# A change to a kernel

A Trainium2 kernel in raw Bass. Each change is traced through the code before it is run; then its result is given, and at the end why.

## The inputs

From the reference program:

~~~python
kernel_name = 'mk_decoder_preln_d2_seqx_r8_99a5a8'
~~~

The reference program's inputs, by name, type and shape:

~~~text
x: float32 [4, 256, 256]
ctx_2048: float32 [4, 256, 256]
itok_BxS_13_99985: int32 [4, 256]
L0_attn_Wqkv: float32 [256, 768]
L0_attn_Wo: float32 [256, 256]
L0_ffn_Wg: float32 [16, 256]
L0_ffn_W1: float32 [16, 176, 256]
L0_ffn_W3: float32 [16, 176, 256]
L0_ffn_W2: float32 [16, 256, 176]
L0_ffn_Ws1: float32 [352, 256]
L0_ffn_Ws3: float32 [352, 256]
L0_ffn_Ws2: float32 [256, 352]
L1_attn_w_qkv: float32 [768, 256]
L1_attn_w_proj: float32 [256, 256]
L1_ffn_w_gate: float32 [1024, 256]
L1_ffn_w_up: float32 [1024, 256]
L1_ffn_w_down: float32 [256, 1024]
L1_ffn_ln_weight: float32 [1024]
~~~

## The kernel

This version passes the check below. Parts that the changes do not touch are left out, as marked.

~~~python
from contextlib import ExitStack
import numpy as np
import concourse.bass as bass
from concourse import mybir
ALU = mybir.AluOpType
ACT = mybir.ActivationFunctionType
AX = mybir.AxisListType
F32 = mybir.dt.float32
F16 = mybir.dt.float16
BF16 = mybir.dt.bfloat16
I32 = mybir.dt.int32
U32 = mybir.dt.uint32
RADD = bass.bass_isa.ReduceOp.add
RMAX = bass.bass_isa.ReduceOp.max
P = 128
B, S, D = 4, 256, 256
T = B * S
KT = D // P
JT = S // P
H, HD = 16, 16
G4 = H // 4
# ... lines 22 to 30 left out
HASH_PAIRS = HASH_TILES // 2
VOCAB = 12500
INNER = 1024
LN_EPS, RMS_EPS = 1e-5, 1e-6
ROUND = 12582912.0
FP8_MAX = 448.0
# ... lines 37 to 42 stand in the diff
MIXED = {it: (MOE_PAIRS * (it - 2), MOE_PAIRS) for it in range(2, 2 + B)}
MIXED[6] = (ALL_MOE, 2 * HASH_PAIRS)
MIXED[7] = (ALL_MOE + 2 * HASH_PAIRS, HASH_PAIRS)
MIXED[8] = (ALL_MOE + 3 * HASH_PAIRS, HASH_PAIRS)
def pair_of(n):
    return ("moe", n // MOE_PAIRS, n % MOE_PAIRS) if n < ALL_MOE else \
# ... lines 49 to 61 left out
def is_limited(it):
    return 2 <= it < 7
# ... lines 64 to 95 left out
C_ID, C_QK, C_KQ, C_COS, C_SIN, C_SELH, C_PAD = 0, P, 2 * P, 3 * P, 3 * P + 32, 3 * P + 64, 3 * P + 80
C_COLS = C_PAD + 12
def constants():
# ... lines 99 to 109 left out
    for row in (0, 16, 64, 80):
        c[row:row + 16, C_SELH:C_SELH + 16] = np.eye(16)
# ... lines 112 to 122 left out
        self.sem, self.per = sem, per
    def at(self, turn, k):
        return turn * self.per + k
def decoder(nc, x, tok, w0, wg, ctxT, w1, w3, w2, tern, lnw, const, ident16, sel0, out):
    ctx = ExitStack()
    with ctx:
        cursor = [-(-nc.sbuf_base // 32) * 32]
        def sb(name, shape, dt, at=None):
            size = int(np.prod(shape[1:])) * {F32: 4, F16: 2, BF16: 2, I32: 4}[dt]
            if at is None:
                at = cursor[0]
                cursor[0] += -(-size // 32) * 32
            t = nc.alloc_sbuf_tensor_at(name, shape, dt, offset=at)
            assert at + size <= nc.sbuf_usable_end, (name, at + size)
            return t
        def sig(name, per=1):
            return Signal(ctx.enter_context(nc.semaphore(name)), per)
        xs = sb("xs", [P, 2 * B, D], F32)
        cst = sb("cst", [P, C_COLS], F32)
        id16 = sb("id16", [P, P], F16)
        idb = sb("idb", [P, P], BF16)
        mask_qk = sb("mask_qk", [P, 4, P], BF16)
        mask_kq = sb("mask_kq", [P, 4, P], BF16)
        selh = sb("selh", [P, H, P], BF16)
        half = sb("half", [P, 11], F32)
        wt_at = cursor[0]
        w0h = sb("w0h", [P, 2080], F16)
        w0l = sb("w0l", [P, 2080], F16)
        c8 = sb("c8", [P, B, KT, D], F16)
        wt = sb("wt", [P, 3, TERN], F16, at=wt_at)
        assert cursor[0] >= wt_at + 3 * TERN * 2
        wt0 = sb("wt0", [P, TERN], F16)
        csw = sb("csw", [P, B, KT, 2], F32)
        ch = sb("ch", [P, B, KT, D], F16)
        cl = sb("cl", [P, B, KT, D], F16)
        wh = [sb(f"w{n}h", [P, W_COLS], F16) for n in (1, 3)]
        wl = [sb(f"w{n}l", [P, W_COLS], F16) for n in (1, 3)]
        w2h = sb("w2h", [P, W_COLS], F16)
        w2l = sb("w2l", [P, W_COLS], F16)
# ... lines 162 to 165 left out
        hh = sb("hh", [P, 2, 512], F16, at=stage_at + 6144)
        hl = sb("hl", [P, 2, 512], F16)
        tstage = sb("tstage", [P, TERN], F32, at=stage_at + 8192)
        absj = sb("absj", [P, 1024], BF16, at=stage_at + 16384)
        sels = sb("sels", [P, MOE_PAD], F16)
        yah = sb("yah", [P, 3, KT, S], F16)
        yal = sb("yal", [P, 3, KT, S], F16)
        qTs, kTs = zip(*[(sb(f"qT{n}", [P, H // 2, S], F16), sb(f"kT{n}", [P, H // 2, S], F16)) for n in range(2)])
        pk0 = sb("pk0", [P, 2, 2, 512], F32)
        pk1e = sb("pk1e", [P, 2, 512], F32)
        qst = sb("qst", [P, JT, H, 64], F16)
        kst = sb("kst", [P, JT, H, 64], F16)
        vts = [sb(f"vt{n}", [P, JT, H, 32], F32) for n in range(2)]
# ... lines 179 to 186 left out
        yTh = sb("yTh", [P, KT, S], F16)
        yTl = sb("yTl", [P, KT, S], F16)
        ra_at = cursor[0]
        rA = sb("rA", [P, 512], F32)
        rB = sb("rB", [P, 512], F32)
        rr_at = cursor[0]
# ... lines 193 to 201 stand in the diff
        am = sb("am", [P, 8], F32)
        sf = sb("sf", [P, 8], F32)
        ri = sb("ri", [P, 8], F32)
        sc = sb("sc", [P, 8], F32)
        sd = sb("sd", [P, 8], F32)
        cmb = sb("cmb", [P, JT, KT, 2], F32)
        qf = sb("qf", [P, JT, D], F32, at=ra_at)
        cf = sb("cf", [P, JT, D], F32, at=rr_at)
        qh = sb("qh", [P, JT, D], F16)
        qq = sb("qq", [P, JT, D], F16)
# ... lines 212 to 226 left out
        ctk = sb("ctk", [P, JT, P], F16)
        cT = sb("cT", [P, T], F16)
# ... lines 229 to 251 left out
        fqT = sb("fqT", [P, 2, 8, P], F16, at=w_at + 32768)
# ... lines 253 to 263 left out
        fyT = sb("fyT", [P, 2, KT, S], F16, at=w_at + 45376)
        cd = sb("cd", [P, E1, KT, D], F32, at=w_at + 55616)
        ps = ctx.enter_context(nc.psum_tensor("ps", [P, 8, 512], F32))
        def bank16(n, dt=F16):
            return ps[:, n, :].bitcast(dt)
        ident = cst[:, C_ID:C_ID + P]
        def slice_of(q):
            n, part = (2, q - 2) if 2 <= q < 2 + B else (q % 2, q // 2 if q < 2 else q // 2 - B // 2)
            cols = slice(part * W_SLICE, (part + 1) * W_SLICE)
# ... lines 273 to 312 left out
        qk_hi = sig("qk_hi", 2)
        v_ok = sig("v_ok", 2)
        qk_st = sig("qk_st", 2)
        st_T = sig("st_T", 4)
        st_a = sig("st_a", 2)
# ... lines 318 to 324 stand in the diff
        s_exp = sig("s_exp", 6)
        p_ok = sig("p_ok", 12)
        pm_ok = sig("pm_ok", 12)
        av_ok = sig("av_ok", 4)
        oT_ok = sig("oT_ok", 2)
# ... lines 330 to 382 left out
        for it in range(ITS):
# ... lines 384 to 393 left out
        for it in range(ITS):
# ... lines 395 to 398 left out
        for it in range(ITS):
# ... lines 400 to 402 left out
        for it in range(ITS - 1):
# ... lines 404 to 407 left out
        def _(sp):
            sp.dma_start(xb[:, 0:1], x_v[:, 0:1]).then_inc(d_x.sem, 16)
            sp.dma_start(cst[:, :], const).then_inc(d_c.sem, 16)
            sp.dma_start(w0s[:, 0:KT * QKV], w0[:, 0:KT * QKV]).then_inc(d_wqkv.sem, 16)
            sp.dma_start(id16[:, :], ident16).then_inc(d_id.sem, 16)
            sp.dma_start(xb[:, 1:B], x_v[:, 1:B]).then_inc(d_rest.sem, 16)
            sp.dma_start(w0s[:, KT * QKV:2048], w0[:, KT * QKV:2048]).then_inc(d_w0.sem, 16)
            sp.dma_start(w0s[:, 2048:2080], wg).then_inc(d_w0.sem, 16)
# ... lines 416 to 431 stand in the diff
            with sp.Fori(0, B) as b:
                sp.wait_ge(f_add.sem, 2 * b + 2)
                sp.dma_start(out_v[:, bass.ds(b, 1)], xb[:, bass.ds(b, 1)]).then_inc(d_out.sem, 16)
            sp.wait_ge(d_out.sem, 16 * B)
        @block.gpsimd
        def _(g):
            def rsqrt_ln(kind, b):
                ln = ln_turn[kind, b]
                g.wait_ge(moments.sem, ln + 1)
                g.tensor_tensor(ve[:, ln % 2, :], mv[:, ln % 2, :, 1], half[:, 8:10], ALU.add).then_inc(veps.sem, 1)
# ... lines 442 to 445 left out
                if by_scalar(kind, b):
                    g.tensor_tensor(nsh[:, ln % 2, :], mv[:, ln % 2, :, 0], half[:, 2:4], ALU.mult)
                g.tensor_tensor(rstd[:, ln % 2, :], ve[:, ln % 2, :], half[:, 0:2], ALU.pow).then_inc(rstd_ok.sem, 1)
                if by_scalar(kind, b):
                    g.wait_ge(rstd_ok.sem, ln + 1)
                    g.tensor_tensor(nmr[:, ln % 2, :], nsh[:, ln % 2, :], rstd[:, ln % 2, :], ALU.mult).then_inc(shift_ok.sem, 1)
            def split_lo(q):
                if q == 6:
                    g.wait_ge(m_ok.sem, 2)
                g.wait_ge(wst_hi.sem, q + 1)
                _, high, low = slice_of(q)
                for a in range(0, W_SLICE, LOW_PIECE):
                    cols = slice(a, a + LOW_PIECE)
                    last = g.tensor_tensor(low[:, cols], stage[:, q % STAGES, cols], high[:, cols], ALU.subtract)
                last.then_inc(wst_lo.sem, 1)
            def limited(it, n):
                for par in range(2):
                    g.wait_ge(p_ok.sem, p_ok.at(it, 2 * n + par + 1))
                    part = pk1[n // 3][:, par, :].rearrange("p (h q) -> p h q", q=P) if n % 3 == 0 else \
                        pk0[:, n % 3 - 1, par, :].rearrange("p (h q) -> p h q", q=S)[:, :, 0:P]
                    g.affine_select(part, part, [[0, 4 if n % 3 == 0 else 2], [1, P]], ALU.is_ge, 0.0, base=0,
# ... lines 467 to 472 left out
            def ternary(n):
# ... lines 474 to 476 left out
                if n == 0:
                    g.tensor_scalar(wms[:, 0:1], wsc[:, 0:1], 1.0 / (QKV * D), 1e-5, ALU.mult, ALU.max)
                    stepped(g.tensor_scalar(wms[:, 1:2], aall[:, 2:3], 1.0 / (D * D), 1e-5, ALU.mult, ALU.max))
                else:
                    stepped(g.tensor_scalar(wms[:, n + 1:n + 2], wsc[:, 0:1], 1.0 / (INNER * D), 1e-5, ALU.mult, ALU.max))
                ks = slice(0, 2) if n == 0 else slice(n + 1, n + 2)
                g.tensor_tensor(winv[:, ks], wms[:, ks], half[:, 2:2 + ks.stop - ks.start], ALU.pow).then_inc(t_scale.sem, 1)
# ... lines 484 to 486 left out
                for a, z, k in parts:
                    last = g.tensor_scalar(w[:, a:z], w[:, a:z], winv[:, k:k + 1], ROUND, ALU.mult, ALU.add)
# ... lines 489 to 493 left out
                g.tensor_scalar(wt0[:, :] if n == 0 else wt[:, n - 1, :], w, -ROUND, 1.0, ALU.add, ALU.mult).then_inc(tern_q.sem, 1)
            def products(t, c):
# ... lines 496 to 501 left out
                g.tensor_tensor(fw[:, j, c * 512:(c + 1) * 512], fh[:, j, c * 512:(c + 1) * 512],
                                lnwb[:, c * 512:(c + 1) * 512], ALU.mult).then_inc(f_w.sem, 1)
            def inverse_root(t):
                j = t % 2
                g.wait_ge(f_sq.sem, t + 1)
                stepped(g.tensor_tensor(sse[:, j:j + 1], ssq[:, j:j + 1], half[:, 10:11], ALU.add))
                g.tensor_tensor(rms[:, j:j + 1], sse[:, j:j + 1], half[:, 0:1], ALU.pow).then_inc(f_p.sem, 1)
# ... lines 509 to 512 left out
            def low_parts(it, j):
                g.wait_ge(qk_hi.sem, qk_hi.at(it, j + 1))
                q = rr[:, j, 0:D].rearrange("p (h c) -> p h c", h=H)
                k = rr[:, j, D:2 * D].rearrange("p (h c) -> p h c", h=H)
                g.tensor_tensor(qst[:, j, :, 2 * HD:3 * HD], q, qst[:, j, :, 0:HD], ALU.subtract)
                g.tensor_tensor(kst[:, j, :, HD:2 * HD], k, kst[:, j, :, 0:HD], ALU.subtract).then_inc(qk_st.sem, 1)
            def cleared():
                g.memset(half[:, 0:2], -0.5)
                g.memset(half[:, 2:8], -1.0)
                g.memset(half[:, 8:10], LN_EPS)
                g.memset(half[:, 10:11], RMS_EPS)
# ... lines 524 to 532 stand in the diff
                    g.memset(vt[:, :, :, HD:HD + 1], 1.0).then_inc(k_pool.sem, 1)
            def context_maximum():
                g.wait_ge(c_amax.sem, 1)
                g.partition_all_reduce(cam2[:, :], cam[:, :], P, RMAX).then_inc(c_all.sem, 1)
            def context_split():
                g.wait_ge(c_hi.sem, 1)
                for b in range(B):
                    last = g.tensor_tensor(cl[:, b, :, :], cs[:, b, :, :], ch[:, b, :, :], ALU.subtract)
# ... lines 541 to 644 left out
        def _(pe):
            def turn32(src, ready, value, bank=7):
                pe.wait_ge(ready, value)
                for kt in range(KT):
                    for j in range(JT):
                        mm = pe.transpose(ps[:, bank, kt * S + j * P:kt * S + (j + 1) * P],
                                          src[:, j, kt * P:(kt + 1) * P], ident)
                mm.then_inc(fT.sem, 1)
            def awake(bank, count):
                for _ in range(count):
                    pe.matmul(ps[:, bank, :], idb[:, :], selh[:, 0:4, :], start=True, stop=True, skip_group_check=True)
            def awake_first(bank, count):
                pe.wait_ge(k_pool.sem, 1)
                for _ in range(count):
                    pe.matmul(ps[:, bank, 0:2 * P], ctk[:, 0, :], ctk[:, :, :], start=True, stop=True, skip_group_check=True)
            def turn16(src, ready, value, bank=7):
                pe.wait_ge(ready.sem, value)
                for kt in range(KT):
                    for j in range(JT):
                        mm = pe.transpose(bank16(bank)[:, kt * S + j * P:kt * S + (j + 1) * P],
# ... lines 665 to 672 left out
            def unit(n):
                first = 8 * (n // 3)
                return ([first + 2 * i for i in range(4)], P) if n % 3 == 0 else \
                       ([first + 4 * (n % 3 - 1) + 2 * i for i in range(2)], S)
            def stack(it, u):
# ... lines 678 to 686 left out
                src = (qst, kst)[u % 2]
                for pair in range(4):
                    for j in range(JT):
                        h = 8 * (u // 2) + 2 * pair
                        mm = pe.transpose(bank16(6 + u % 2)[:, pair * S + j * P:pair * S + (j + 1) * P],
                                          src[:, j, h:h + 2, :].rearrange("p h c -> p (h c)"), id16[:, :])
                mm.then_inc(st_T.sem, 1)
            def scores_max(it, n):
                if it == ITS:
                    return
                qT, kT = qTs[it % 2], kTs[it % 2]
# ... lines 698 to 703 left out
                if is_mixed(it - 1):
                    if n == 0:
                        pe.wait_ge(p_ok.sem, p_ok.at(it - 1, 12))
                    else:
                        pe.wait_ge(mx_ok.sem, mx_ok.at(it, 2 * n))
                elif n >= 3:
                    pe.wait_ge(mx_ok.sem, mx_ok.at(it, 2 * (n - 3) + 2))
# ... lines 711 to 714 left out
                tiles, width = unit(n)
                qt = 0 if n % 3 == 0 else 1
                first = max_bank(it, n)
                for par in range(2):
                    bank = ps[:, first + par, :].rearrange("p (h k) -> p h k", k=width)
                    pe.matmul(bank[:, :, width - P:width], idb[:, :], mask_qk[:, 0:len(tiles), :],
                              start=True, stop=False, skip_group_check=True)
                for i, h in enumerate(tiles):
                    for par in range(2):
                        r = 64 * par
                        mm = pe.matmul(ps[:, first + par, i * width:(i + 1) * width],
                                       qT[r:r + 48, h // 2, qt * P:(qt + 1) * P], kT[r:r + 48, h // 2, 0:width],
                                       start=False, stop=True, skip_group_check=True)
                mm.then_inc(s_max.sem, 1)
            def awake_for_output(it):
                pe.wait_ge(o_ok.sem, o_ok.at(it, 1))
                awake(1, 7)
            def awake_for_maxima(it, count):
# ... lines 733 to 750 stand in the diff
                    pe.wait_ge(f_lo.sem, f_turn["tail", B - 2] + 1)
                tiles, width = unit(n)
                kt, q0 = (1, P) if n % 3 == 0 else (0, 0)
                first = exp_bank(it, n)
                for par in range(2):
                    if is_limited(it):
                        break
                    bank = ps[:, first + par, :].rearrange("p (h q) -> p h q", q=width)
# ... lines 759 to 774 stand in the diff
                at = (grp % 2) * S
                ready = 6 * (grp // 2) + 4 + 2 * (grp % 2)
                if is_limited(it):
                    pe.wait_ge(pm_ok.sem, pm_ok.at(it - 2, ready))
                else:
# ... lines 780 to 786 left out
                for c in range(4):
                    pe.matmul(ps[32 * c:32 * c + 32, 0, at:at + S], vt[:, 0, 4 * grp + c, :],
                              pk0[:, grp % 2, c % 2, (c // 2) * S:(c // 2 + 1) * S],
                              start=True, stop=False, tile_position=(0, 32 * c), skip_group_check=True)
                for c in range(4):
                    i = 2 * (grp % 2) + c // 2
                    mm = pe.matmul(ps[32 * c:32 * c + 32, 0, at + P:at + S], vt[:, 1, 4 * grp + c, :],
                                   pk1[grp // 2][:, c % 2, i * P:(i + 1) * P],
                                   start=False, stop=True, tile_position=(0, 32 * c), skip_group_check=True)
                mm.then_inc(av_ok.sem, 1)
            def back(it, h):
# ... lines 798 to 802 left out
                for grp in range(2):
                    for j in range(JT):
                        mm = pe.transpose(ps[:, back_bank(it), grp * S + j * P:grp * S + (j + 1) * P],
                                          oTs[:, grp, j * P:(j + 1) * P], ident)
# ... lines 807 to 844 left out
            def router_turned(it):
                pe.wait_ge(ctk_ok.sem, it)
                if not is_mixed(it):
                    pe.wait_ge(mx_ok.sem, mx_ok.at(it + 1, 12))
                for j in range(JT):
                    mm = pe.transpose(bank16(0)[:, j * P:(j + 1) * P], ctk[:, j, :], id16[:, :])
# ... lines 851 to 888 left out
            def first_product(n, which, bank, ready):
                kind, b, p = pair_of(n)
                s = slot_of(kind, b)
                for par in range(tiles_of(n)):
                    for m, (a, c) in enumerate(((0, 0), (0, 1), (1, 0))):
                        for kt in range(KT):
                            w = (wh, wl)[a][which][:, kt * MOE_PAD + (2 * p + par) * P:kt * MOE_PAD + (2 * p + par + 1) * P] \
                                if kind == "moe" else (ch, cl)[a][:, p, kt, par * P:(par + 1) * P]
                            mm = pe.matmul(ps[:, bank, par * S:(par + 1) * S], w, (yah, yal)[c][:, s, kt, :],
                                           start=(m == 0 and kt == 0), stop=(m == 2 and kt == KT - 1))
                mm.then_inc(ready.sem, 1)
            def spread(n):
# ... lines 901 to 904 left out
                for par in range(tiles_of(n)):
                    mm = pe.matmul(ps[:, gate_bank(n), par * S:(par + 1) * S],
                                   sels[:, (2 * p + par) * P:(2 * p + par + 1) * P],
                                   cT[:, b * S:(b + 1) * S], start=True, stop=True)
                mm.then_inc(e_c.sem, 1)
            def down(n):
                kind, b, p = pair_of(n)
                last = tiles_of(n) - 1
                if kind == "moe":
# ... lines 914 to 916 left out
                    bank, first, final = 1, p == 0, n + 1 == pairs_upto(kind, b)
                    terms = [(hh[:, n % 2], w2h), (hh[:, n % 2], w2l), (hl[:, n % 2], w2h)]
                else:
# ... lines 920 to 922 left out
                    bank, first, final = gate_bank(n), True, True
                    terms = [(hs[:, n % 3], None)]
                for par in range(last + 1):
                    for j in range(JT):
                        for m, (inner, w) in enumerate(terms):
                            w = cd[:, p, par, :] if w is None else w[:, (2 * p + par) * D:(2 * p + par + 1) * D]
                            mm = pe.matmul(ps[:, bank, j * D:(j + 1) * D],
                                           inner[:, par * S + j * P:par * S + (j + 1) * P], w,
                                           start=(first and par == 0 and j == 0 and m == 0),
                                           stop=(final and par == last and m + 1 == len(terms)),
                                           skip_group_check=True)
# ... lines 934 to 940 left out
            def outs(it, k):
                first, count = MIXED.get(it, (0, 0))
                if k < count:
                    spread(first + k)
                if 0 < k <= count and (k < MOE_PAIRS or not is_mixture(it)):
                    down(first + k - 1)
# ... lines 947 to 970 left out
            def rounded_turned(b):
# ... lines 972 to 976 left out
                for kt in range(KT):
                    for j in range(JT):
                        mm = pe.transpose(bank16(bank)[:, kt * S + j * P:kt * S + (j + 1) * P],
                                          qh[:, j, kt * P:(kt + 1) * P], id16[:, :])
                mm.then_inc(fr_T.sem, 1)
            def inner_turned(t):
# ... lines 983 to 986 left out
                for c in range(8):
                    if c % 4 == 0:
                        pe.wait_ge(f_q.sem, f_q.at(t, c // 4 + 1))
                    mm = pe.transpose(ps[:, FFN_TURN + c // 4, (c % 4) * P:(c % 4 + 1) * P],
                                      ff[:, t % 2, c * P:(c + 1) * P], ident)
# ... lines 992 to 1265 left out
        def _(act):
            first_cols = KT * QKV
            def first_weights_high(part):
                cols = (slice(0, first_cols), slice(first_cols, 2080))[part]
                act.wait_ge((d_wqkv, d_w0)[part].sem, (16, 32)[part])
                act.activation(w0h[:, cols], w0s[:, cols], ACT.Copy).then_inc(w0_hi.sem, 1)
            def masks_made():
                act.wait_ge(d_c.sem, 16)
                act.activation(idb[:, :], ident, ACT.Copy)
                act.activation(mask_qk[:, :, :], cst[:, None, C_QK:C_QK + P].to_broadcast([P, 4, P]), ACT.Copy)
                act.activation(mask_kq[:, :, :], cst[:, None, C_KQ:C_KQ + P].to_broadcast([P, 4, P]), ACT.Copy)
                act.activation(selh[:, :, :], cst[:, C_SELH:C_SELH + H, None].to_broadcast([P, H, P]),
                               ACT.Copy).then_inc(k_const.sem, 1)
            def context_high():
                act.wait_ge(d_ctx.sem, 16)
                act.activation(ch[:, :, :, :], cs[:, :, :, :], ACT.Copy).then_inc(c_hi.sem, 1)
            def normed(kind, b):
                ln = ln_turn[kind, b]
                dst = y if kind == "head" else yr
# ... lines 1285 to 1291 left out
                for j in range(JT):
                    last = act.activation(dst[:, j, :], xs[:, 2 * (b % B) + j, :], ACT.Identity,
                                          scale=rstd[:, ln % 2, j:j + 1], bias=nmr[:, ln % 2, j:j + 1])
                last.then_inc(ya_ok.sem, 1)
            def split_hi(kind, b, dst, bank=7):
                act.wait_ge(fT.sem, f_turn[kind, b] + 1)
                act.activation(dst, ps[:, bank, :].rearrange("p (k t) -> p k t", k=KT), ACT.Copy).then_inc(f_hi.sem, 1)
            def output_high(it):
                split_hi("output", it, yTh[:, :, :])
            def rounded_rows(kind, b):
                src, dst, ready = {"head": (y, qh, hq_ok), "output": (o, qq, q_ok), "ffn": (y, qh, fr_ok)}[kind]
# ... lines 1303 to 1307 left out
                for j in range(JT):
                    last = act.activation(qf[:, j, :], src[:, j, :], ACT.Copy, scale=sc[:, j:j + 1], bias=ROUND)
                last.then_inc(r_q.sem, 1)
                act.wait_ge(r_q.sem, r_turn[kind, b] + 1)
                act.activation(dst[:, :, :], qf[:, :, :], ACT.Copy, bias=-ROUND).then_inc(ready.sem, 1)
            def quantised(kind, b, bank=7):
                act.wait_ge(q_T.sem, q_turn[kind, b] + 1)
                act.activation(yTh[:, :, :], bank16(bank)[:, 0:KT * S].rearrange("p (k t) -> p k t", k=KT),
                               ACT.Copy).then_inc(q_ev.sem, 1)
# ... lines 1317 to 1323 left out
            def stacks(it, j):
# ... lines 1325 to 1329 left out
                q = rr[:, j, 0:D].rearrange("p (h c) -> p h c", h=H)
                k = rr[:, j, D:2 * D].rearrange("p (h c) -> p h c", h=H)
                act.activation(vts[it % 2][:, j, :, 0:HD], ps[:, 7, 0:D].rearrange("p (h c) -> p h c", h=H), ACT.Copy,
                               scale=1.0 if it < B else scalh[:, it % 2, j:j + 1]).then_inc(v_ok.sem, 1)
                for slot in range(2):
                    act.activation(qst[:, j, :, slot * HD:(slot + 1) * HD], q, ACT.Copy)
                    last = act.activation(kst[:, j, :, 2 * slot * HD:(2 * slot + 1) * HD], k, ACT.Copy)
                last.then_inc(qk_hi.sem, 1)
            def turned_queries(it, u):
# ... lines 1339 to 1341 left out
                act.activation(qTs[it % 2][:, 4 * u:4 * u + 4, :], bank16(6)[:, :].rearrange("p (a t) -> p a t", a=4),
                               ACT.Copy).then_inc(st_a.sem, 1)
            def turned_keys(it, u):
                if it == ITS:
                    return
                act.wait_ge(st_T.sem, st_T.at(it, 2 * u + 2))
                act.activation(kTs[it % 2][:, 4 * u:4 * u + 4, :], bank16(7)[:, :].rearrange("p (a t) -> p a t", a=4),
                               ACT.Copy).then_inc(st_d.sem, 1)
# ... lines 1350 to 1363 stand in the diff
                    act.wait_ge(av_ok.sem, av_ok.at(it, n - 3))
                for par in range(2):
                    dst = pk1[n // 3][:, par, :] if n % 3 == 0 else pk0[:, n % 3 - 1, par, :]
                    act.activation(dst, ps[:, exp_bank(it, n) + par, :], ACT.Exp,
                                   scale=float(HD) ** -0.5).then_inc(p_ok.sem, 1)
# ... lines 1369 to 1376 left out
            def router_turned(b):
                act.wait_ge(cw_T.sem, b + 1)
                act.activation(cT[:, b * S:(b + 1) * S], bank16(0)[:, 0:S], ACT.Copy).then_inc(cw_ok.sem, 1)
            def slices(q):
# ... lines 1381 to 1384 left out
                act.activation(slice_of(q)[1], stage[:, q % STAGES, :], ACT.Copy).then_inc(wst_hi.sem, 1)
# ... lines 1386 to 1399 left out
            def inner_high(n):
# ... lines 1401 to 1404 left out
                act.activation(hh[:, n % 2, 0:w], hs[:, n % 3, 0:w], ACT.Copy).then_inc(e_hi.sem, 1)
            def sil(it, k):
                first, count = MIXED.get(it, (0, 0))
                if k and is_mixture(it):
                    inner_high(first + k - 1)
                if k < count:
                    silu_of(first + k)
# ... lines 1412 to 1414 left out
            def rounded_turned(b):
                act.wait_ge(fr_T.sem, b + 1)
                act.activation(fyT[:, b % 2, :, :], bank16(rounded_bank(b))[:, 0:KT * S].rearrange("p (k t) -> p k t", k=KT),
                               ACT.Copy).then_inc(fr_ev.sem, 1)
            def silu(t, c):
# ... lines 1420 to 1422 left out
                act.activation(fs[:, j, c * 512:(c + 1) * 512], ps[:, ffn_banks(t, c)[0], :], ACT.Silu,
                               scale=gg[:, b % 2, 0, j:j + 1]).then_inc(f_sil.sem, 1)
            def squares(t):
                j = t % 2
                act.wait_ge(f_h.sem, f_h.at(t, 2))
                act.activation(fsq[:, j, :], fh[:, j, :], ACT.Square, scale=float(INNER) ** -0.5,
                               accum_out=ssq[:, j:j + 1]).then_inc(f_sq.sem, 1)
            def rounded(t):
# ... lines 1431 to 1434 left out
                for c in range(2):
                    act.activation(ff[:, j, c * 512:(c + 1) * 512], fw[:, j, c * 512:(c + 1) * 512], ACT.Copy,
                                   scale=gd[:, j:j + 1], bias=ROUND).then_inc(f_q.sem, 1)
            def down(t):
                for c in range(2):
                    act.wait_ge(f_qT.sem, f_qT.at(t, c + 1))
                    act.activation(fqT[:, t % 2, 4 * c:4 * c + 4, :],
                                   ps[:, FFN_TURN + c, :].rearrange("p (c t) -> p c t", c=4),
                                   ACT.Copy, bias=-ROUND).then_inc(f_ev.sem, 1)
# ... lines 1444 to 1494 left out
            def phase_b0(it):
# ... lines 1496 to 1499 left out
                sil(it, 8)
                quantised("context", it)
                if it == 0:
                    slices(7)
                    slices(8)
# ... lines 1505 to 1511 stand in the diff
                    normed("head", it + 2)
                if it == 3:
                    magnitudes(1)
                sil(it, 11)
                sil(it, 12)
            def phase_b1(it):
                b = it - B
                sil(it, 7)
                rounded_rows("output", b)
                quantised("output", b, turn_bank(it))
                sil(it, 8)
                sil(it, 9)
# ... lines 1524 to 1530 stand in the diff
                experts_hi("hash", b, turn_bank(it))
                if b < 2:
                    magnitudes(b + 2)
                sil(it, 11)
                sil(it, 12)
            first_weights_high(0)
            normed("head", 0)
            first_turn(0)
            masks_made()
            first_weights_high(1)
            context_high()
            stacks(0, 0)
            stacks(0, 1)
# ... lines 1544 to 1550 stand in the diff
                phase_a(it)
                phase_b0(it)
            for it in range(B, ITS - 1):
                phase_a(it)
                phase_b1(it)
            last = ITS - 1
# ... lines 1557 to 1625 left out
        def _(dve):
# ... lines 1627 to 1631 left out
            TT, TS = dve.tensor_tensor, dve.tensor_scalar
            def to_e4m3(out16, src, e, m):
                for part in range(3):
                    link(to_e4m3_part(out16, src, e, m, part))
                return to_e4m3_part(out16, src, e, m, 3)
            def to_e4m3_part(out16, src, e, m, part):
                if part == 0:
                    return TS(e.bitcast(U32), src.bitcast(U32), 0x7F800000, None, ALU.bitwise_and)
                if part == 1:
                    return TS(m, e, FP8_LEAST, FP8_ROUND, ALU.max, ALU.mult)
                if part == 2:
                    return TT(e, src, m, ALU.add)
                return TT(out16, e, m, ALU.subtract)
# ... lines 1645 to 1655 left out
            def normalised(kind, b, dst=y, own=True):
                ln = ln_turn[kind, b]
                dve.wait_ge(rstd_ok.sem, ln + 1)
                if dst is y:
# ... lines 1660 to 1664 left out
                for j in range(JT):
                    last = TS(dst[:, j, :], tile_of(b % B, j), mv[:, ln % 2, j, 0:1], rstd[:, ln % 2, j:j + 1],
                              ALU.subtract, ALU.mult)
# ... lines 1668 to 1672 left out
            def constants_made():
                dve.wait_ge(d_c.sem, 16)
                dve.tensor_copy(gm[:, :, 4:12], cst[:, None, C_PAD:C_PAD + 8].to_broadcast([P, JT, 8]))
                dve.tensor_copy(mk[:, :, 16:20], cst[:, None, C_PAD:C_PAD + 4].to_broadcast([P, JT, 4]))
            def token_experts():
# ... lines 1678 to 1684 left out
                TT(toh[:, :, :], tge[:, :, 0:E1], tge[:, :, 1:E1 + 1], ALU.subtract).then_inc(t_ok.sem, 1)
            def first_weights_low(part):
                a, z = ((0, KT * QKV), (KT * QKV, 2080))[part]
                dve.wait_ge(w0_hi.sem, part + 1)
                TT(w0l[:, a:z], w0s[:, a:z], w0h[:, a:z], ALU.subtract).then_inc(w0_lo.sem, 1)
# ... lines 1690 to 1696 left out
            def context_scaled():
                dve.wait_ge(c_all.sem, 1)
                link(TS(cam[:, :], cam2[:, :], 1e-6, None, ALU.max))
                TS(csw[:, :, :, :].rearrange("p e k n -> p (e k n)"), cam[:, :], 1.0 / FP8_MAX, None, ALU.mult)
                link(dve.reciprocal(cri[:, :], cam[:, :]))
                link(TS(cam2[:, :], cri[:, :], FP8_MAX, None, ALU.mult))
                link(TT(blocks(cq), blocks(cs), cam2[:, :, None].to_broadcast([P, 16, P]), ALU.mult))
            def context_rounded(part):
                last = to_e4m3_part(flat(c8), flat(cq), flat(ce), flat(cm), part)
                if part < 3:
# ... lines 1707 to 1709 left out
            def split_lo(kind, b, dst, high, bank=7):
                dve.wait_ge(f_hi.sem, f_turn[kind, b] + 1)
                TT(dst, ps[:, bank, :].rearrange("p (k t) -> p k t", k=KT), high, ALU.subtract).then_inc(f_lo.sem, 1)
# ... lines 1713 to 1715 left out
            def int8(kind, b, src, scales):
# ... lines 1717 to 1721 left out
                TS(sd[:, 0:2], sf[:, 0:2], 1.0 / 127.0, None, ALU.mult)
                link(dve.reciprocal(ri[:, 0:2], sf[:, 0:2]))
                for worth, w in scales:
                    TS(worth, sd[:, 0:2], wms[:, w:w + 1], None, ALU.mult)
                TS(sc[:, 0:2], ri[:, 0:2], 127.0, None, ALU.mult).then_inc(r_sc.sem, 1)
            def low_parts(it, j):
# ... lines 1728 to 1730 left out
                q = rr[:, j, 0:D].rearrange("p (h c) -> p h c", h=H)
                k = rr[:, j, D:2 * D].rearrange("p (h c) -> p h c", h=H)
                TT(qst[:, j, :, 2 * HD:3 * HD], q, qst[:, j, :, 0:HD], ALU.subtract)
                TT(kst[:, j, :, HD:2 * HD], k, kst[:, j, :, 0:HD], ALU.subtract).then_inc(qk_st.sem, 1)
            def maximum(it, n):
                if it == ITS:
                    return
                dve.wait_ge(s_max.sem, s_max.at(it, n + 1))
# ... lines 1739 to 1754 stand in the diff
                dve.wait_ge(oo_ps.sem, oo_ps.at(it, h + 1))
                heads = ps[:, back_bank(it), :].rearrange("p (g j h c) -> p g j h c", g=2, j=JT, h=4)
                for j in range(JT):
                    last = dve.reciprocal(rc[:, j, :, :], heads[:, :, j, :, HD])
                link(last)
                for j in range(JT):
                    last = TT(o[:, j, P * h:P * h + P].rearrange("p (g h c) -> p g h c", g=2, h=4), heads[:, :, j, :, 0:HD],
                              rc[:, j, :, :, None].to_broadcast([P, 2, 4, HD]), ALU.mult)
# ... lines 1763 to 1774 left out
            def queries_keys(it, j):
# ... lines 1776 to 1778 left out
                if it < B:
                    qk = ps[:, 6, :].rearrange("p (h c) -> p h c", c=HD)
                    cosb = cst[:, None, C_COS + HD * j:C_COS + HD * (j + 1)].to_broadcast([P, 2 * H, HD])
                    TT(rA[:, :].rearrange("p (h c) -> p h c", c=HD), qk, cosb, ALU.mult)
                    pairs = lambda t: t.rearrange("p (h c two) -> p h c two", c=HD // 2, two=2)
                    for s_ in range(2):
                        sinb = cst[:, C_SIN + HD * j:C_SIN + HD * (j + 1)].rearrange("p (c two) -> p c two", two=2)[:, None, :, s_]
                        last = TT(pairs(rB[:, :])[:, :, :, s_], pairs(ps[:, 6, :])[:, :, :, 1 - s_],
                                  sinb.to_broadcast([P, 2 * H, HD // 2]), ALU.mult)
                    link(last)
                    TT(rr[:, j, :], rA[:, :], rB[:, :], ALU.add).then_inc(rope_ok.sem, 1)
                else:
                    TS(rr[:, j, :], ps[:, 6, :], scalh[:, it % 2, j:j + 1], None, ALU.mult).then_inc(rope_ok.sem, 1)
                dve.wait_ge(rope_ok.sem, rope_ok.at(it, j + 1))
            def router_scores(b):
# ... lines 1794 to 1796 left out
                TT(lgt[:, :, :], lg, lnm[:, :, None].to_broadcast([P, JT, E0]), ALU.add).then_inc(lg_d.sem, 1)
            def router_groups(b):
# ... lines 1799 to 1801 left out
                link(TT(prob[:, :, :], lex[:, :, :], lrc[:, :, None].to_broadcast([P, JT, E0]), ALU.mult))
# ... lines 1803 to 1810 left out
                link(TT(gs[:, :, :], gm[:, :, 0:4], gr[:, :, 0:4], ALU.is_gt))
                link(TS(gs1[:, :, :], gs[:, :, :], -1.0, None, ALU.add))
            def router_experts(b):
                for j in range(JT):
                    last = TT(cw[:, j, :].rearrange("p (g e) -> p g e", g=4), prob[:, j, :].rearrange("p (g e) -> p g e", g=4),
                              gs[:, j, :, None].to_broadcast([P, 4, 4]), ALU.mult)
                link(last)
                for j in range(JT):
                    last = TT(mk[:, j, 0:E0].rearrange("p (g e) -> p g e", g=4), cw[:, j, :].rearrange("p (g e) -> p g e", g=4),
                              gs1[:, j, :, None].to_broadcast([P, 4, 4]), ALU.add)
# ... lines 1821 to 1828 left out
                link(TT(cw[:, :, :], mk[:, :, 0:E0], mr[:, :, 0:E0], ALU.subtract))
                link(dve.tensor_copy(ctk[:, :, 0:E0], cw[:, :, :]))
                TT(ctk[:, :, E0:2 * E0], cw[:, :, :], ctk[:, :, 0:E0], ALU.subtract).then_inc(ctk_ok.sem, 1)
            def times_up(n):
# ... lines 1833 to 1836 left out
                TT(hs[:, n % 3, 0:w], hs[:, n % 3, 0:w], ps[:, up_bank(n), 0:w], ALU.mult).then_inc(e_hb.sem, 1)
            def times_share(n):
# ... lines 1839 to 1841 left out
                TT(hs[:, n % 3, 0:w], hs[:, n % 3, 0:w], ps[:, gate_bank(n), 0:w], ALU.mult).then_inc(e_hc.sem, 1)
            def inner_low(n):
                dve.wait_ge(e_hi.sem, n + 1)
                w = tiles_of(n) * S
                TT(hl[:, n % 2, 0:w], hs[:, n % 3, 0:w], hh[:, n % 2, 0:w], ALU.subtract).then_inc(e_lo.sem, 1)
            def own_added(n):
# ... lines 1848 to 1854 left out
                for j in range(JT):
                    last = dve.scalar_tensor_tensor(tile_of(b, j), ps[:, gate_bank(n), j * D:(j + 1) * D],
                                                    toh[:, 2 * b + j, p:p + 1], tile_of(b, j), ALU.mult, ALU.add)
                last.then_inc(e_add.sem, 1)
                dve.wait_ge(e_add.sem, turn + 1)
            def hb(it, k):
                first, count = MIXED.get(it, (0, 0))
                if k and is_mixture(it) and not (k == 8 and it < B):
                    inner_low(first + k - 1)
                if k < count:
                    times_up(first + k)
# ... lines 1866 to 1868 left out
            def own(it, k):
                first, count = MIXED.get(it, (0, 0))
                if first >= ALL_MOE and 0 < k <= count:
                    own_added(first + k - 1)
            def experts_added(b):
                dve.wait_ge(e_dn.sem, pairs_upto("moe", b))
                TT(xj(b), xj(b), ps[:, 1, :].rearrange("p (j d) -> p j d", j=JT), ALU.add).then_inc(xm_ok.sem, 1)
# ... lines 1876 to 1889 left out
            def inner(t, c):
# ... lines 1891 to 1895 left out
                dve.scalar_tensor_tensor(fh[:, j, cols], ps[:, ffn_banks(t, c)[1], :], gg[:, b % 2, 1, j:j + 1],
                                         fs[:, j, cols], ALU.mult, ALU.mult).then_inc(f_h.sem, 1)
# ... lines 1898 to 1901 left out
            def rounded(t):
# ... lines 1903 to 1905 left out
                link(TS(gb[:, one], ga[:, one], rms[:, one], 1e-5, ALU.mult, ALU.max))
                TS(gf[:, one], gb[:, one], wms[:, 4:5], 1.0 / 127.0, ALU.mult, ALU.mult)
# ... lines 1908 to 1910 left out
                TS(gd[:, one], gc[:, one], 127.0, rms[:, one], ALU.mult, ALU.mult).then_inc(f_g.sem, 1)
            def added(t):
                b, j = divmod(t, 2)
                dve.wait_ge(f_dn.sem, t + 1)
                dve.scalar_tensor_tensor(tile_of(b, j), ps[:, ffn_out_bank(t), 0:D], gf[:, j:j + 1], tile_of(b, j),
                                         ALU.mult, ALU.add).then_inc(f_add.sem, 1)
# ... lines 1917 to 1986 left out
            def phase_b0(it):
# ... lines 1988 to 2005 left out
                maximum(it + 1, 4)
                context_factors(it)
                if b:
                    router_experts(b - 1)
                hb(it, 9)
# ... lines 2011 to 2017 stand in the diff
                context_added(it)
# ... lines 2019 to 2024 stand in the diff
                hb(it, 7)
                maximum(it + 1, 2)
                hc(it, 7)
                own(it, 7)
                maximum(it + 1, 3)
# ... lines 2030 to 2033 left out
                hc(it, 8)
                own(it, 8)
                if b == 0:
                    router_experts(it - 1)
                hb(it, 9)
# ... lines 2039 to 2050 stand in the diff
                dve.wait_ge(att_ok.sem, b + 1)
                TT(xj(b), xj(b), ps[:, 6, :].rearrange("p (j d) -> p j d", j=JT), ALU.add).then_inc(x_ok.sem, 1)
                dve.wait_ge(x_ok.sem, 2 * b + 1)
            def context_quantised(b):
                dve.wait_ge(y_ok.sem, y_turn["context", b] + 1)
                if b == B - 1:
# ... lines 2057 to 2059 left out
                TS(sd[:, 0:4], sf[:, 0:4], 1.0 / FP8_MAX, None, ALU.mult)
                link(dve.reciprocal(ri[:, 0:4], sf[:, 0:4]))
                link(TS(sc[:, 0:4], ri[:, 0:4], FP8_MAX, None, ALU.mult))
                link(TT(four(cf), four(y), sc[:, 0:4, None].to_broadcast([P, 4, P]), ALU.mult))
                to_e4m3(qq[:, :, :].rearrange("p j d -> p (j d)"), cf[:, :, :].rearrange("p j d -> p (j d)"),
                        rA[:, :], rB[:, :]).then_inc(q_ok.sem, 1)
            def context_factors(b):
                for j in range(JT):
                    last = TT(cmb[:, j, :, :], sd[:, 2 * j:2 * j + 2, None].to_broadcast([P, KT, 2]), csw[:, b, :, :], ALU.mult)
                link(last)
            def context_added(b):
                dve.wait_ge(xa_ok.sem, b + 1)
                scaled = rr[:, :, :].rearrange("p j (k n c) -> p (j k n) c", k=KT, n=2)
                link(TT(scaled, ps[:, 6:8, :].rearrange("p j (k n c) -> p (j k n) c", k=KT, n=2),
                        cmb[:, :, :, :].rearrange("p j k n -> p (j k n)")[:, :, None].to_broadcast([P, 8, P]), ALU.mult))
                link(TT(xj(b), xj(b), rr[:, :, 0:D], ALU.add))
                TT(xj(b), xj(b), rr[:, :, D:2 * D], ALU.add).then_inc(x_ok.sem, 1)
# ... lines 2077 to 2080 left out
            def ternary_added(it):
                b = it - B
                dve.wait_ge(att_ok.sem, it + 1)
                for j in range(JT):
                    last = dve.scalar_tensor_tensor(tile_of(b, j), ps[:, out_bank(it), j * D:(j + 1) * D], scal[:, j:j + 1],
                                                    tile_of(b, j), ALU.mult, ALU.add)
# ... lines 2087 to 2102 left out
            maxima_low(0)
# ... lines 2104 to 2214 left out
~~~

## The check

Each version is built for the chip and then run in the instruction-level simulator with its race detector on. The run must end, and the outputs must be finite and agree with the reference within bounds. A version can fail by a data race, a semaphore race, a deadlock, NaN or inf, wrong values, a read of memory that it has not written, or a refusal by the build. The simulator fills memory that was never written with NaN and refuses most reads of bytes that still belong to an earlier tile. The race detector takes semaphore waits and drains, with what follows from them, as order. Queue order serves between TensorE's matmuls and transposes, except in the row-tile case below; on another engine it does not order a compute instruction's write after an earlier compute instruction's read, whatever the distance. It also counts as data races, when nothing orders them, two engines on one PSUM bank and 32-partition quadrant, reads included; two matmuls from different row tiles of one tiling mode into one bank and quadrant; and two Pool instructions in which different Q7 cores both read or both write the same 16 partitions, the cores being counted from each operand's start partition. A wait on an engine's compute instruction covers its earlier compute instructions. Most reads of SBUF or PSUM bytes last written under another tensor's name are refused, padding included.

## Change 1, to the kernel above

~~~diff
--- before.py
+++ after.py
@@ -37,6 +37,7 @@
 FP8_LEAST = 2.0 ** -6
 FP8_ROUND = 1.5 * 2.0 ** 20
 MASKED = -1e30
+M_UNIT = 64.0
 MAX_BANKS = (2, 4, 0)
 ITS = 2 * B
 ALL_MOE = B * MOE_PAIRS
@@ -193,9 +194,9 @@
         rr = sb("rr", [P, JT, 512], F32)
         pk1o = sb("pk1o", [P, 2, 512], F32)
         pk1 = (pk1e, pk1o)
-        nmx = sb("nmx", [P, JT, H], F32)
-        mtok = sb("mtok", [P, JT, 2, 64], BF16)
-        mT = sb("mT", [P, S], BF16)
+        nmx = sb("nmx", [P, JT, 2, H // 2], F32)
+        mh = sb("mh", [P, S], F16)
+        ml = sb("ml", [P, S], F16)
         oTs = sb("oTs", [P, 2, S], F32)
         rc = sb("rc", [P, 2, JT, 4], F32)
         o = sb("o", [P, JT, D], F32)
@@ -318,7 +319,7 @@
         st_d = sig("st_d", 2)
         s_max = sig("s_max", 6)
         mx_ok = sig("mx_ok", 12)
-        m_hi = sig("m_hi")
+        d_m = sig("d_m", 64)
         m_lo = sig("m_lo")
         m_T = sig("m_T")
         m_ok = sig("m_ok")
@@ -416,16 +417,29 @@
             sp.dma_start(cs[:, :, :, :], ctxT).then_inc(d_ctx.sem, 16)
             sp.dma_start(tki[:, :], tok).then_inc(d_sel.sem, 16)
             sp.dma_start(sels[:, :], sel0).then_inc(d_sel.sem, 16)
+            def maxima_rows(it):
+                for half, row in ((mh, 48), (ml, 49)):
+                    sp.wait_ge(*((m_ok.sem, m_ok.at(it, 1)) if row == 48 else (m_lo.sem, m_lo.at(it, 1))))
+                    for par in range(2):
+                        r = 64 * par + row
+                        sp.dma_start(qTs[it % 2][r:r + 1, :, :],
+                                     half[8 * par:8 * par + 8, :]).then_inc(d_m.sem, 16)
             sp.wait_ge(w0_lo.sem, 2)
             for q in range(W_SLICES):
+                if q in (3, 9):
+                    maxima_rows(q // 9)
                 if q >= STAGES:
                     sp.wait_ge(wst_lo.sem, q - STAGES + 1)
                 sp.dma_start(stage[:, q % STAGES, :], slice_of(q)[0]).then_inc(d_wst[q % STAGES].sem, 16)
+            maxima_rows(2)
             sp.wait_ge(wst_lo.sem, W_SLICES)
             for n in range(4):
                 if n:
+                    maxima_rows(n + 2)
                     sp.wait_ge(tern_q.sem, n)
                 sp.dma_start(tstage[:, :], tern[:, n * TERN:(n + 1) * TERN]).then_inc(d_ts.sem, 16)
+            maxima_rows(6)
+            maxima_rows(7)
             sp.wait_ge(xm_ok.sem, B)
             sp.dma_start(cd[:, :, :, :], ctxT).then_inc(d_cd.sem, 16)
             sp.dma_start(lnwb[:, :], lnw[None, :].to_broadcast([P, INNER])).then_inc(d_lnw.sem, 16)
@@ -524,9 +538,9 @@
                 for vt in vts:
                     g.memset(vt[:, :, :, :], 0.0)
                 g.memset(qst[:, :, :, 48:64], 0.0)
-                g.memset(kst[:, :, :, 48:64], 0.0)
+                g.memset(kst[:, :, :, 48:50], M_UNIT)
+                g.memset(kst[:, :, :, 50:64], 0.0)
                 g.memset(asum[:, :], 0.0)
-                g.memset(mtok[:, :, :, :], 0.0)
                 g.memset(ctk[:, :, :], 1.0).then_inc(k_pool.sem, 1)
                 g.wait_ge(k_pool.sem, 1)
                 for vt in vts:
@@ -733,18 +747,17 @@
                 pe.wait_ge(mx_ok.sem, mx_ok.at(it, 8))
                 awake(2, count)
             def maxima_turned(it):
-                pe.wait_ge(m_lo.sem, m_lo.at(it, 1))
+                pe.wait_ge(mx_ok.sem, mx_ok.at(it, 12))
                 if 2 <= it <= B + 1:
                     pe.wait_ge(cw_ok.sem, it - 1)
                 for j in range(JT):
-                    mm = pe.transpose(bank16(0, BF16)[:, j * P:(j + 1) * P],
-                                      mtok[:, j, :, :].rearrange("p a c -> p (a c)"), idb[:, :])
+                    mm = pe.transpose(ps[0:H, 0, j * P:(j + 1) * P], nmx[:, j, :, :].rearrange("p r a -> p (r a)"), ident)
                 mm.then_inc(m_T.sem, 1)
             def scores_exp(it, n):
                 qT, kT = qTs[it % 2], kTs[it % 2]
                 back_by = 1 if is_mixed(it) and it < ITS - 1 else 2
                 if n == 0:
-                    pe.wait_ge(m_ok.sem, m_ok.at(it, 1))
+                    pe.wait_ge(d_m.sem, d_m.at(it, 64))
                 if n >= back_by:
                     pe.wait_ge(p_ok.sem, p_ok.at(it, 2 * (n - back_by) + 2))
                 elif it == ITS - 1 and n == 1:
@@ -759,16 +772,11 @@
                     pe.matmul(bank[:, :, 0:P], idb[:, :], mask_kq[:, 0:len(tiles), :],
                               start=True, stop=False, skip_group_check=True)
                 for i, h in enumerate(tiles):
-                    for part in range(2):
-                        for par in range(2):
-                            r = 64 * par
-                            dst = ps[:, first + par, i * width:(i + 1) * width]
-                            if part == 0:
-                                pe.matmul(dst, selh[r:r + 48, h + par, :], mT[r:r + 48, q0:S],
-                                          start=(is_limited(it) and i == 0), stop=False, skip_group_check=True)
-                            else:
-                                mm = pe.matmul(dst, kT[r:r + 48, h // 2, kt * P:(kt + 1) * P],
-                                               qT[r:r + 48, h // 2, q0:S], start=False, stop=True, skip_group_check=True)
+                    for par in range(2):
+                        r = 64 * par
+                        mm = pe.matmul(ps[:, first + par, i * width:(i + 1) * width],
+                                       kT[r:r + 50, h // 2, kt * P:(kt + 1) * P], qT[r:r + 50, h // 2, q0:S],
+                                       start=(is_limited(it) and i == 0), stop=True, skip_group_check=True)
                 mm.then_inc(s_exp.sem, 1)
             def values(it, grp):
                 vt = vts[it % 2]
@@ -1350,14 +1358,11 @@
             def turned(it, h):
                 act.wait_ge(av_ok.sem, av_ok.at(it, 2 * h + 2))
                 act.activation(oTs[:, :, :], ps[:, 0, :].rearrange("p (g t) -> p g t", g=2), ACT.Copy).then_inc(oT_ok.sem, 1)
-            def maxima_high(it):
-                act.wait_ge(mx_ok.sem, mx_ok.at(it, 12))
-                for j in range(JT):
-                    last = act.activation(mtok[:, j, :, 0:H], nmx[:, j, None, :].to_broadcast([P, 2, H]), ACT.Copy)
-                last.then_inc(m_hi.sem, 1)
             def maxima_turned(it):
                 act.wait_ge(m_T.sem, m_T.at(it, 1))
-                act.activation(mT[:, :], bank16(0, BF16)[:, 0:S], ACT.Copy).then_inc(m_ok.sem, 1)
+                if it:
+                    act.wait_ge(d_m.sem, d_m.at(it - 1, 64))
+                act.activation(mh[0:H, :], ps[0:H, 0, 0:S], ACT.Copy, scale=1.0 / M_UNIT).then_inc(m_ok.sem, 1)
             def exponentials(it, n):
                 act.wait_ge(s_exp.sem, s_exp.at(it, n + 1))
                 if n > 3:
@@ -1505,7 +1510,6 @@
                 sil(it, 9)
                 if it:
                     router_turned(it - 1)
-                maxima_high(it + 1)
                 sil(it, 10)
                 maxima_turned(it + 1)
                 if it < 2:
@@ -1524,7 +1528,6 @@
                 if b == 0:
                     router_turned(it - 1)
                 if it + 1 < ITS:
-                    maxima_high(it + 1)
                     maxima_turned(it + 1)
                 sil(it, 10)
                 normed("tail", b)
@@ -1544,7 +1547,6 @@
             for u in range(2):
                 turned_queries(0, u)
                 turned_keys(0, u)
-            maxima_high(0)
             maxima_turned(0)
             normed("head", 1)
             for it in range(B):
@@ -1739,16 +1741,17 @@
                 first = 8 * (n // 3) + (4 * (n % 3 - 1) if n % 3 else 0)
                 heads, width = (4, P) if n % 3 == 0 else (2, S)
                 for par in range(2):
-                    dve.tensor_reduce(nmx[:, int(n % 3 > 0), first + par:first + 2 * heads:2],
+                    dve.tensor_reduce(nmx[:, int(n % 3 > 0), par, first // 2:first // 2 + heads],
                                       ps[:, max_bank(it, n) + par, :].rearrange("p (h k) -> p h k", k=width),
                                       AX.X, ALU.max, negate=True).then_inc(mx_ok.sem, 1)
             def maxima_low(it):
                 if it == ITS:
                     return
-                dve.wait_ge(m_hi.sem, m_hi.at(it, 1))
-                for j in range(JT):
-                    last = TT(mtok[:, j, :, H:2 * H], nmx[:, j, None, :].to_broadcast([P, 2, H]), mtok[:, j, :, 0:H], ALU.subtract)
-                last.then_inc(m_lo.sem, 1)
+                dve.wait_ge(m_ok.sem, m_ok.at(it, 1))
+                if it:
+                    dve.wait_ge(d_m.sem, d_m.at(it - 1, 64))
+                dve.scalar_tensor_tensor(ml[0:H, :], ps[0:H, 0, 0:S], 1.0 / M_UNIT, mh[0:H, :],
+                                         ALU.mult, ALU.subtract).then_inc(m_lo.sem, 1)
             def normal(it, h):
                 if it > B:
                     dve.wait_ge(r_q.sem, r_turn["output", it - 1 - B] + 1)
@@ -2011,7 +2014,6 @@
                 hc(it, 9)
                 maximum(it + 1, 5)
                 own(it, 9)
-                maxima_low(it + 1)
                 if b < B - 2:
                     first_norm(b + 2)
                 hb(it, 10)
@@ -2019,6 +2021,7 @@
                 hc(it, 10)
                 own(it, 10)
                 ending(it)
+                maxima_low(it + 1)
             def phase_b1(it):
                 b = it - B
                 output_rounded(it)
@@ -2039,12 +2042,12 @@
                 maximum(it + 1, 5)
                 hc(it, 9)
                 own(it, 9)
-                maxima_low(it + 1)
                 hb(it, 10)
                 hc(it, 10)
                 experts_lo("hash", b, turn_bank(it))
                 own(it, 10)
                 ending(it)
+                maxima_low(it + 1)
             def output_low(it):
                 split_lo("output", it, yTl[:, :, :], yTh[:, :, :])
             def output_added(b):
~~~

### Trace

1. Hunks in the diff's order.
   - `M_UNIT = 64.0` is added.
   - `nmx` becomes [P, JT, 2, 8]. `mtok` and `mT` go, and fp16 `mh` and `ml` [P, 256] come.
   - Semaphore `m_hi` goes, and `d_m` (64 per turn) comes.
   - SP gains `maxima_rows(it)`: four DMAs from `mh`/`ml` rows into `qTs[it % 2]` rows 48, 49, 112 and 113. It is placed before slices 3 and 9, after the slices, inside the ternary loop, and twice before the `cd` load.
   - Pool sets `kst` columns 48:50 to 64 and drops the `mtok` memset.
   - PE `maxima_turned` transposes fp32 `nmx` into bank 0, partitions 0:16, after `mx_ok` 12. `scores_exp` waits on `d_m` and uses 50 rows, with no `selh` term.
   - ACT drops `maxima_high`, and its `maxima_turned` writes `mh`.
   - DVE `maximum` writes the new layout. `maxima_low` writes `ml` from bank 0 and moves behind `ending(it)`.

2. Head layout. Unit n=1 has `first = 0`, `heads = 2`, so par 1 writes `nmx[:, 1, 1, 0:2]`, which is heads 1 and 3. Unit n=5 has first = 8+4 = 12 and writes indices 6:8. The transposed row is 8·par + h//2. The DMA moves rows 8·par to 8·par+7 into `qTs` row 64·par+48, one row per h//2 slot. `scores_exp` reads `qT[r:r+50, h // 2, ...]`, so each head gets its own maximum. The factors 1/64 and 64 cancel.

3. Are rows 48 and 49 written before use? `qst` columns 48:64 are zero and `kst` columns 48:50 are 64, so the turned copies fill every row first. The DMAs then overwrite the query rows. For the low row, SP waits on `m_lo`; for the high row, on `m_ok`, an ACT instruction queued after `turned_queries`. `scores_exp` n=0 waits for the full 64 of its turn.

4. Can `d_m` counts mix between turns? Turn it+1 needs `m_ok` of it+1, and ACT gives that only after `act.wait_ge(d_m.sem, d_m.at(it - 1, 64))`, there evaluated for the previous turn. All 64 increments of one turn therefore precede the next turn's. The same wait protects `mh` against rewriting: the low-row DMAs follow `m_lo`, so the DVE read of `mh` is over too. `ml` has its own `d_m` wait.

5. Operands of the new instructions. The fp32 transpose has a [128, 16] input and 16 output partitions in PSUM, in the input dtype. `scalar_tensor_tensor` takes one PSUM input and one SBUF input, both at partition 0, and writes fp16 to SBUF, which suits VectorE. In the exp matmul the two parities go to different banks. With `is_limited`, the first tile clears the bank's bits and later tiles overwrite where bits are clear, as the Trainium skill's PSUM page describes.

6. Bank 0: ACT reads it, then DVE after `m_ok`. The removed PE wait on `m_lo` also covered the DVE reads of maxima, and `mx_ok` 12 covers those. PE's `scores_exp` now waits on `d_m`, which stands behind `m_lo`. PE's order between `maxima_turned` and `scores_exp` is left out.

7. SP is one in-order issue stream, so does each `maxima_rows` sit ahead of something its own turn needs?
   - Turn 0 before slice 3: the printed ACT prelude has no `slices` before `maxima_turned(0)`, so `m_ok` 1 does not need slice 3.
   - Turn 1 before slice 9: ACT needs slices 7 and 8 before `maxima_turned(1)`, and both loads come ahead of `maxima_rows(1)`.
   - Turn 3 before ternary load 1: `m_ok` of turn 3 comes in it=2, while `magnitudes(1)` is in it=3. That order is satisfiable.
   - Turn 4 before load 2: `m_ok` of turn 4 comes in it=3, `magnitudes(2)` in it=4.
   - Turn 5 before load 3: `m_ok` of turn 5 comes in it=4, `magnitudes(3)` in it=5.

8. The tail of that stream is `maxima_rows(6)`, `maxima_rows(7)`, `sp.wait_ge(xm_ok.sem, B)`, then `sp.dma_start(cd[:, :, :, :], ctxT)`. Turn 6 is met in it=5. Turn 7 needs `m_ok` = 8, produced by `maxima_turned(it + 1)` in ACT's `phase_b1(6)`. So `cd` cannot be loaded until late in it=6. Does it=6 use `cd`?

9. `MIXED[6] = (ALL_MOE, 2 * HASH_PAIRS)`. `pair_of` gives these numbers a kind other than "moe". `ch` is indexed by pair p over B=4 entries and `own_added` has `toh[:, 2 * b + j, p:p + 1]`, so HASH_PAIRS appears to be 4 and the count 8. `outs(6, k)` calls `down(first + k - 1)` for k from 1, and `down` takes `w = cd[:, p, par, :]`. The down matmuls of it=6 therefore need `cd`. Their exact waits are left out, but no other load of `cd` is printed.

10. Does `m_ok` 8 depend on those downs? ACT waits on `m_T` of turn 7, PE on `mx_ok.at(7, 12)`, and DVE gives the last of these in `maximum(7, 5)`. In DVE's `phase_b1(6)` the order is `own(it, 7)`, `maximum(it + 1, 3)`, then `own(it, 8)`, and only later `maximum(it + 1, 5)`. `own(6, 7)` is `own_added(first + 6)`, which adds the PSUM result of that pair's `down`. The lines holding its wait are left out, yet it must follow the down matmul.

11. The cycle is closed. SP waits for `m_ok` 8 before loading `cd`. `m_ok` 8 needs `m_T` 8, which needs `mx_ok` of turn 7. That needs DVE past `own(6, 7)`, which needs PE's hash `down`, which needs `cd`. Before the change SP held only `xm_ok` B before this load, satisfied by the mixture experts ending with it=5. The reordering alone creates the cycle, independent of timing.

12. Could the moved `maxima_low` stall sooner? `scores_exp(it+1, 0)` now needs DVE past `ending(it)`. The body of `ending` and PE's phase order are left out, so nothing is claimed there, and it would also be a hang. `maxima_rows(7)` additionally waits on `m_lo` 8, after `ending(6)`, which only tightens the cycle.

13. Weighing. Head layout, scaling, buffer reuse and semaphore counts close. The certain fault is SP's wait for turn 7 ahead of the `cd` load that it=6 consumes. The forecast is a deadlock in it=6, with SP, PE, DVE and ACT each waiting on the next. If `down` had no guard, unwritten `cd` would be read instead, but the passing version needs that guard.

Verdict before the run: it deadlocks (chance of passing: 4 in 100).

### Result

The version deadlocked.

~~~text
DeadlockException: Deadlock detected!
simulate(): machine quiescent with 53 timeline(s) still parked — deadlock:
  core 0 I-260: parked on SemWait { wait: SyncWait { sync_type: semaphore, id: 151, ant_name: Some("m_ok"), wait_mode: sem_ge_imm, wait_value: Some(8), wait_reg: None }, receive_overhead_ns: 0 }
  core 0 I-4800: parked on SemWait { wait: SyncWait { sync_type: semaphore, id: 113, ant_name: Some("d_cd"), wait_mode: sem_ge_imm, wait_value: Some(16), wait_reg: None }, receive_overhead_ns: 29 }
  core 0 I-6504: parked on SemWait { wait: SyncWait { sync_type: semaphore, id: 180, ant_name: Some("e_a"), wait_mode: sem_ge_imm, wait_value: Some(55), 
~~~

## Trying a fix

Step 11 found this cycle. SP's I-260 is parked on m_ok for 8, and I-4800 on d_cd for 16; I-6504's line is cut after e_a, 55. Turn 7's rows must be issued behind the cd load, with turn 6's rows left ahead of it.

~~~diff
--- before.py
+++ after.py
@@ -440,8 +440,8 @@
                 sp.dma_start(tstage[:, :], tern[:, n * TERN:(n + 1) * TERN]).then_inc(d_ts.sem, 16)
             maxima_rows(6)
-            maxima_rows(7)
             sp.wait_ge(xm_ok.sem, B)
             sp.dma_start(cd[:, :, :, :], ctxT).then_inc(d_cd.sem, 16)
             sp.dma_start(lnwb[:, :], lnw[None, :].to_broadcast([P, INNER])).then_inc(d_lnw.sem, 16)
+            maxima_rows(7)
             with sp.Fori(0, B) as b:
                 sp.wait_ge(f_add.sem, 2 * b + 2)
~~~

The cd load then needs only turn 6's rows and xm_ok 4, both due ahead of the hash downs, so the hash downs can run and m_ok can reach 8. The output loop behind turn 7's rows feeds only d_out. The four DMAs, their order by turn and the counts stay. What remains is a hidden fault in it=6 or it=7: bank 0 reused before the later maxima_low, or a value error. Earlier turns ran without a reported race. Chance of passing: 80 in 100.

The patched version passed the check.

The pass confirms that moving turn 7's rows behind the `cd` load ends the deadlock; the patched version was not run on a chip. It cures the fault with no added wait and keeps the change. The forecast's "needs only turn 6's rows and xm_ok 4" is too narrow: SP's earlier waits, such as `tern_q` 3, also precede the load. Turn 7's rows now follow the `cd` and `lnwb` issues, and the output loop still follows them.

## Why change 1 failed

A wait blocks everything behind it in one engine's stream, so a load must not stand behind a wait that its own consumer has to satisfy, directly or through other engines, with work that needs that load. The rule comes from the code and the message. Before the change no SP wait ahead of the `cd` load depended on turn 7. The Trainium skill's page on debugging hangs lists an unsatisfiable set of semaphore waits as a cause of hangs, so a chip would hang too (not run).

The trace in hindsight. Steps 8 to 11 decided it. Step 11 is false in "Before the change SP held only `xm_ok` B before this load": SP also waited earlier for `w0_lo` 2, `wst_lo` up to `W_SLICES` and `tern_q` 1, 2 and 3. None of those depends on turn 7, so the cycle stands. Step 9's HASH_PAIRS of 4 is a guess. Step 10 rests on the left-out wait in `own_added`, step 3 on the left-out ACT order for later turns, and step 7 skips `maxima_rows(2)`, which is met in it=1. The printed `d_cd` wait settles step 13's doubt about a guard. The patched version keeps `maxima_low` behind `ending(it)` and passes, which settles step 12's.

To carry over. When blocking waits are added to a DMA issuing stream that already carries other loads, check for each later load whether the new wait depends, directly or through other engines, on work that needs that load.
